# Selective state-space adapter gated by a top-2 mixture of eight experts

A Trainium2 kernel in raw Bass, and a series of changes to it. Each change is traced through the code, then its result is given.

The kernel handles 16 sequences of 512 tokens. For each it normalises `x`, projects down, runs a folded causal convolution and a 16-state selective scan, projects up, and multiplies the result by the SiLU of a top-2 mixture of eight experts before adding the residual. Beside the sync stream, which loads and stores, four engine streams each run a 16-step `sequence`: in it the scan and experts of sequence `s` are interleaved with the front jobs of `s + 1` and the back jobs of `s - 1`. Matmul results pass through eight PSUM banks, with `pM` shared by front and back jobs, `pF` alternating between expert jobs, and `pB`, `pC` and `pY` serving the scan. Ordering between the streams is by hand-counted semaphores, whose thresholds in `sequence` are computed from the sequence, the step and the job position.

## The inputs

The reference program's inputs, by name, type and shape:

~~~text
L0_attn_x: float32 [16, 512, 256]
L0_attn_W_down: float32 [256, 128]
L0_attn_b_down: float32 [128]
L0_attn_W_in: float32 [128, 512]
L0_attn_conv_w: float32 [256, 4]
L0_attn_conv_b: float32 [256]
L0_attn_W_x: float32 [256, 64]
L0_attn_W_dt: float32 [32, 256]
L0_attn_b_dt: float32 [256]
L0_attn_A_log: float32 [256, 16]
L0_attn_D_skip: float32 [256]
L0_attn_W_out: float32 [256, 128]
L0_attn_ln_g: float32 [128]
L0_attn_ln_b: float32 [128]
L0_attn_W_up: float32 [128, 256]
L0_attn_b_up: float32 [256]
L0_ffn_gate: float32 [256, 8]
L0_ffn_W1: float32 [8, 256, 512]
L0_ffn_b1: float32 [8, 512]
L0_ffn_W2: float32 [8, 512, 256]
L0_ffn_b2: float32 [8, 256]
~~~

## The kernel

This version passes the check below.

~~~python
from contextlib import ExitStack
import concourse.bass as bass
from concourse import mybir
ALU = mybir.AluOpType
ACT = mybir.ActivationFunctionType
AX = mybir.AxisListType
F32 = mybir.dt.float32
BF16 = mybir.dt.bfloat16
P = 128
NSEQ, L, D = 16, 512, 256
TT = L // P
KD = D // P
BD = 128
DIN = 256
NH = DIN // P
NST = 16
TAPS = 4
DTR = 32
E, HID = 8, 512
KH = HID // P
TOP_K = 2
EPS = 1e-5
LAG = 2
FRONT = ["T0", "T1", "G", "H", "V0", "V1", "Z0", "Z1", "GT", "X", "D0", "D1"]
FRONT_AT = {1: ["T0", "T1"], 2: ["G", "H"], 4: ["V0", "V1"], 5: ["Z0", "Z1"], 8: ["GT", "X"], 9: ["D0", "D1"]}
BACK = ["M", "MT", "S0", "S1"]
BACK_AT = {3: ["M"], 5: ["MT"], 6: ["S0", "S1"]}
def expert_jobs():
    steps = []
    for e in range(E):
        steps.append(([("gb", 0, 0), ("gb", 0, 1)] if e == 0 else []) + [("h", e, 0), ("h", e, 1)]
                     + ([("o", e - 1, 0)] if e else []))
        steps.append([("h", e, 2), ("h", e, 3)] + ([("o", e - 1, 1)] if e else []))
    steps[-1] += [("o", E - 1, 0), ("o", E - 1, 1)]
    return steps
EXPERT_STEPS = expert_jobs()
EXPERT_POS = {job: i for i, job in enumerate(j for step in EXPERT_STEPS for j in step)}
NFF = len(EXPERT_POS)
ACC_STEPS = 2 + E * TT
def build(nc, x, W_down, b_down, W_in, conv_w, conv_b, W_x, W_dt, b_dt, A_log, D_skip, W_out, ln_g, ln_b,
          W_up, b_up, gate, W1, b1, W2, b2, out):
    with ExitStack() as ctx:
        def sb(name, shape, dt=F32):
            return ctx.enter_context(nc.sbuf_tensor(name, shape, dt))
        def ps(name):
            return ctx.enter_context(nc.psum_tensor(name, [P, 512], F32))
        def sem(name):
            return ctx.enter_context(nc.semaphore(name))
        w_down = sb("w_down", [P, KD, BD])
        w_in = sb("w_in", [P, 2 * DIN])
        w_conv = sb("w_conv", [P, TAPS, DIN])
        w_x = sb("w_x", [P, NH, 2 * NST + DTR])
        w_dt = sb("w_dt", [64, DIN])
        w_out = sb("w_out", [P, NH, BD])
        w_up = sb("w_up", [P, D])
        w_up_g = sb("w_up_g", [P, D])
        w_gate = sb("w_gate", [P, KD, E])
        w1 = sb("w1", [P, E, KD, HID])
        w2 = sb("w2", [P, E, KH, D])
        b1_c = sb("b1_c", [P, E, KH])
        b2_r = sb("b2_r", [E, D])
        b_down_c = sb("b_down_c", [P, 1])
        conv_w_c = sb("conv_w_c", [P, NH, TAPS])
        conv_b_c = sb("conv_b_c", [P, NH])
        b_dt_c = sb("b_dt_c", [P, NH])
        a_log_c = sb("a_log_c", [P, NH, NST])
        a_exp = sb("a_exp", [P, NH, NST])
        a_neg = sb("a_neg", [P, NH, NST])
        d_skip_c = sb("d_skip_c", [P, NH])
        ln_g_c = sb("ln_g_c", [P, 1])
        ln_b_c = sb("ln_b_c", [P, 1])
        ln_b_wide = sb("ln_b_wide", [P, P])
        b_up_r = sb("b_up_r", [P, D])
        up_const = sb("up_const", [P, D])
        ident = sb("ident", [P, P])
        ones = sb("ones", [P, P])
        select = sb("select", [96, 2 * NST, P], BF16)
        lower = sb("lower", [P, E, E])
        eps_c = sb("eps_c", [P, 1])
        x_in = sb("x_in", [P, TT, D])
        ln_stats = sb("ln_stats", [P, TT, 6])
        ln_mv = sb("ln_mv", [P, TT, 2])
        ln_log = sb("ln_log", [P, TT])
        ln_rstd = sb("ln_rstd", [P, TT])
        xnT = sb("xnT", [P, 2, KD, L])
        logits = sb("logits", [P, TT, E])
        lmax = sb("lmax", [P, TT])
        lexp = sb("lexp", [P, TT, E])
        lsum = sb("lsum", [P, TT])
        linv = sb("linv", [P, TT])
        prob = sb("prob", [P, TT, E])
        above = sb("above", [P, TT, E, E])
        equal = sb("equal", [P, TT, E, E])
        rank = sb("rank", [P, TT, E])
        mask = sb("mask", [P, TT, E])
        picked = sb("picked", [P, TT, E])
        psum_k = sb("psum_k", [P, TT])
        pguard = sb("pguard", [P, TT])
        pinv = sb("pinv", [P, TT])
        gates = sb("gates", [P, 2, TT, E])
        gatesT = sb("gatesT", [E, L])
        h_pad = sb("h_pad", [P, TAPS - 1 + L])
        xz = sb("xz", [P, 2, 2 * NH, L])
        xdbl = sb("xdbl", [64, L])
        bc = sb("bc", [96, 2, L], BF16)
        bc_rest = sb("bc_rest", [32, L])
        bc_mid = sb("bc_mid", [32, L], BF16)
        dt_v = sb("dt_v", [P, NH, L])
        dt_m = sb("dt_m", [P, NH, L])
        dt = sb("dt", [P, 2, NH, L])
        u = sb("u", [P, 2, NH, L])
        decay = sb("decay", [P, 2, NH, L])
        drive = sb("drive", [P, NH, L])
        state = sb("state", [P, 2, NH, L])
        c_wide = sb("c_wide", [P, 2, L])
        skip = dt_m
        mix = dt_v[:, :, :].rearrange("p h (c d) -> p (h c) d", d=D)
        hT = sb("hT", [P, 2, KH, L])
        acc = sb("acc", [P, 2, TT, D])
        tap_diag = hT[:, 0, 0:2, :].rearrange("p a (b m) -> p (a b) m", b=4).rearrange("p (t h) m -> p t h m", h=NH)
        m_sb = dt_m[:, 0, :].rearrange("p (c m) -> p c m", c=TT)
        m_stats = sb("m_stats", [P, TT, 6])
        m_mv = sb("m_mv", [P, TT, 2])
        m_log = sb("m_log", [P, TT])
        m_rstd = sb("m_rstd", [P, TT])
        mnT = dt_m[:, 1, :]
        res = sb("res", [P, TT, D])
        pB = [ps("pB0"), ps("pB1")]
        pC = ps("pC")
        pY = [ps("pY0"), ps("pY1")]
        pF = [ps("pF0"), ps("pF1")]
        pM = ps("pM")
        w_ready = sem("w_ready")
        w_ffn_ready = sem("w_ffn_ready")
        x_loaded = sem("x_loaded")
        xres_loaded = sem("xres_loaded")
        stored = sem("stored")
        consts_base = sem("consts_base")
        consts_ready = sem("consts_ready")
        taps_diag = sem("taps_diag")
        taps_wide = sem("taps_wide")
        w_made = sem("w_made")
        lnb_wide = sem("lnb_wide")
        lnb_up = sem("lnb_up")
        a_exp_ready = sem("a_exp_ready")
        a_ready = sem("a_ready")
        stats_step = sem("stats_step")
        rstd_step = sem("rstd_step")
        xn_ready = sem("xn_ready")
        front_filled = sem("front_filled")
        front_drained = sem("front_drained")
        back_filled = sem("back_filled")
        back_drained = sem("back_drained")
        gate_step = sem("gate_step")
        gate_exp = sem("gate_exp")
        gates_ready = sem("gates_ready")
        pick_step = sem("pick_step")
        dve_passed = sem("dve_passed")
        pool_passed = sem("pool_passed")
        consts_pool = sem("consts_pool")
        silu_done = sem("silu_done")
        split_step = sem("split_step")
        bc_shifted = sem("bc_shifted")
        negabs_ready = sem("negabs_ready")
        dt_exp = sem("dt_exp")
        dt_ln = sem("dt_ln")
        onep_ready = sem("onep_ready")
        dt_rest = sem("dt_rest")
        dt_ready = sem("dt_ready")
        u_ready = sem("u_ready")
        b_wide_ready = sem("b_wide_ready")
        c_wide_ready = sem("c_wide_ready")
        c_copied = sem("c_copied")
        decay_ready = sem("decay_ready")
        drive_ready = sem("drive_ready")
        scanned = sem("scanned")
        seen_ready = sem("seen_ready")
        summed = sem("summed")
        y_read = sem("y_read")
        gated = sem("gated")
        m_stats_step = sem("m_stats_step")
        m_rstd_step = sem("m_rstd_step")
        mn_ready = sem("mn_ready")
        ffn_gate_ready = sem("ffn_gate_ready")
        mixed = sem("mixed")
        out_ready = sem("out_ready")
        ffn_filled = sem("ffn_filled")
        ffn_free = [sem("ffn_free0"), sem("ffn_free1")]
        relu_done = sem("relu_done")
        acc_step = sem("acc_step")
        def front_count(f, job):
            return f * len(FRONT) + FRONT.index(job) + 1
        def back_count(b, job):
            return b * len(BACK) + BACK.index(job) + 1
        x_v = x.rearrange("s (c p) d -> s p c d", p=P)
        out_v = out.rearrange("s (c p) d -> s p c d", p=P)
        def column(v, n):
            return v.rearrange("(c p) -> p c", p=P) if n > 1 else v.rearrange("(p c) -> p c", c=1)
        small_loads = [
            (w_down[:, :, :], W_down.rearrange("(k p) m -> p k m", p=P)),
            (w_in[:, :], W_in),
            (w_x[:, :, 0:2 * NST], W_x.rearrange("(k p) m -> p k m", p=P)[:, :, DTR:]),
            (w_x[:, :, 2 * NST:], W_x.rearrange("(k p) m -> p k m", p=P)[:, :, 0:DTR]),
            (w_dt[32:64, :], W_dt),
            (w_out[:, :, :], W_out.rearrange("(k p) m -> p k m", p=P)),
            (w_up[:, :], W_up),
            (w_gate[:, :, :], gate.rearrange("(k p) m -> p k m", p=P)),
            (b_down_c[:, :], column(b_down, 1)),
            (conv_w_c[:, :, :], conv_w.rearrange("(c p) k -> p c k", p=P)),
            (conv_b_c[:, :], column(conv_b, NH)),
            (b_dt_c[:, :], column(b_dt, NH)),
            (a_log_c[:, :, :], A_log.rearrange("(c p) n -> p c n", p=P)),
            (d_skip_c[:, :], column(D_skip, NH)),
            (ln_g_c[:, :], column(ln_g, 1)),
            (ln_b_c[:, :], column(ln_b, 1)),
            (b_up_r[:, :], b_up.partition_broadcast(P)),
        ]
        n_small = 16 * len(small_loads)
        block = ctx.enter_context(nc.Block())
        @block.sync
        def _(sp):
            def load_x(f):
                sp.wait_ge(front_filled, front_count(f - 1, "T1"))
                sp.dma_start(x_in[:, :, :], x_v[f]).then_inc(x_loaded, 16)
            def load_residual(b):
                sp.wait_ge(stored, 16 * b)
                sp.dma_start(res[:, :, :], x_v[b]).then_inc(xres_loaded, 16)
            def store(b):
                sp.wait_ge(out_ready, b + 1)
                sp.dma_start(out_v[b], res[:, :, :]).then_inc(stored, 16)
            sp.dma_start(x_in[:, :, :], x_v[0]).then_inc(x_loaded, 16)
            for dst, src in small_loads:
                with nc.allow_non_contiguous_dma(reason="bias columns, once"):
                    sp.dma_start(dst, src).then_inc(w_ready, 16)
            with nc.allow_non_contiguous_dma(reason="bias columns, once"):
                sp.dma_start(b1_c[:, :, :], b1.rearrange("e (c p) -> p e c", p=P)).then_inc(w_ffn_ready, 16)
            sp.dma_start(b2_r[:, :], b2).then_inc(w_ffn_ready, 16)
            for e in range(E):
                sp.dma_start(w1[:, e, :, :], W1[e].rearrange("(k p) h -> p k h", p=P)).then_inc(w_ffn_ready, 16)
                sp.dma_start(w2[:, e, :, :], W2[e].rearrange("(k p) d -> p k d", p=P)).then_inc(w_ffn_ready, 16)
            load_x(1)
            load_residual(0)
            load_x(2)
            store(0)
            with sp.Fori(1, NSEQ - 2) as s:
                load_residual(s)
                load_x(s + 2)
                store(s)
            for b in (NSEQ - 2, NSEQ - 1):
                load_residual(b)
                store(b)
            sp.wait_ge(stored, 16 * NSEQ)
        n_ffn = 16 * (2 + 2 * E)
        @block.tensor
        def _(pe):
            mm = nc.tensor.matmul
            def spread(s, q, n):
                g = s * NST + n
                if n == 0:
                    pe.wait_ge(split_step, 4 * (s + 1))
                    pe.wait_ge(bc_shifted, 2 * (s + 1))
                if n >= 2 or not isinstance(s, int) or s > 0:
                    pe.wait_ge(drive_ready, g - 1)
                mm(pB[n % 2][:, :], select[:, n, :], bc[:, q, :], start=True, stop=True).then_inc(b_wide_ready, 1)
                pe.wait_ge(c_copied, g)
                mm(pC[:, :], select[:, NST + n, :], bc[:, q, :], start=True, stop=True).then_inc(c_wide_ready, 1)
            def add_up(s, n):
                pe.wait_ge(seen_ready, s * NST + n + 1)
                if n == 0:
                    pe.wait_ge(y_read, s)
                for half in range(NH):
                    last = mm(pY[half][:, :], ident[:, :], state[:, n % 2, half, :],
                              start=(n == 0), stop=(n == NST - 1), skip_group_check=True)
                last.then_inc(summed, 1)
            def bank_free(front_done, back_done):
                if front_done is not None:
                    pe.wait_ge(front_drained, front_done)
                if back_done is not None:
                    pe.wait_ge(back_drained, back_done)
            def front_job(f, q, job, back_done):
                bank_free(front_count(f, job) - 1, back_done)
                if job in ("T0", "T1"):
                    pe.wait_ge(xn_ready, f + 1)
                    k = int(job[1])
                    for c in range(TT):
                        last = nc.tensor.transpose(pM[:, c * P:(c + 1) * P], x_in[:, c, k * P:(k + 1) * P], ident[:, :])
                elif job == "G":
                    for c in range(TT):
                        for k in range(KD):
                            last = mm(pM[:, c * E:(c + 1) * E], xnT[:, q, k, c * P:(c + 1) * P], w_gate[:, k, :],
                                      start=(k == 0), stop=(k == KD - 1))
                elif job == "H":
                    for k in range(KD):
                        last = mm(pM[:, :], w_down[:, k, :], xnT[:, q, k, :], start=(k == 0), stop=(k == KD - 1))
                elif job in ("V0", "V1"):
                    half = int(job[1])
                    for t in range(TAPS):
                        last = mm(pM[:, :], w_conv[:, t, half * P:(half + 1) * P], h_pad[:, t:t + L],
                                  start=(t == 0), stop=(t == TAPS - 1))
                elif job in ("Z0", "Z1"):
                    half = int(job[1])
                    last = mm(pM[:, :], w_in[:, DIN + half * P:DIN + (half + 1) * P], h_pad[:, TAPS - 1:],
                              start=True, stop=True)
                elif job == "GT":
                    pe.wait_ge(gates_ready, f + 1)
                    for c in range(TT):
                        last = nc.tensor.transpose(pM[0:E, c * P:(c + 1) * P], gates[:, q, c, :], ident[:, :])
                elif job == "X":
                    pe.wait_ge(silu_done, f + 1)
                    for k in range(NH):
                        last = mm(pM[0:64, :], w_x[:, k, :], xz[:, q, k, :], start=(k == 0), stop=(k == NH - 1))
                else:
                    half = int(job[1])
                    last = mm(pM[:, :], w_dt[32:64, half * P:(half + 1) * P], xdbl[32:64, :], start=True, stop=True)
                last.then_inc(front_filled, 1)
            def back_job(b, job, front_done):
                bank_free(front_done, None if job == BACK[0] else back_count(b, job) - 1)
                if job == "M":
                    pe.wait_ge(gated, b + 1)
                    for c in range(TT):
                        for k in range(NH):
                            last = mm(pM[:, c * BD:(c + 1) * BD], skip[:, k, c * P:(c + 1) * P], w_out[:, k, :],
                                      start=(k == 0), stop=(k == NH - 1))
                elif job == "MT":
                    pe.wait_ge(mn_ready, b + 1)
                    for c in range(TT):
                        last = nc.tensor.transpose(pM[:, c * P:(c + 1) * P], m_sb[:, c, :], ident[:, :])
                else:
                    j = int(job[1])
                    for c in range(2):
                        t = 2 * j + c
                        last = mm(pM[:, c * D:(c + 1) * D], mnT[:, t * P:(t + 1) * P], w_up_g[:, :],
                                  start=True, stop=True)
                last.then_inc(back_filled, 1)
            def expert_job(s, q, job):
                kind, e, i = job
                pos = EXPERT_POS[job]
                bank = pF[pos % 2]
                if pos >= 2 or not isinstance(s, int) or s > 0:
                    pe.wait_ge(ffn_free[pos % 2], s * (NFF // 2) + pos // 2)
                if kind == "gb":
                    for c in range(2):
                        t = 2 * i + c
                        last = mm(bank[:, c * D:(c + 1) * D], gatesT[:, t * P:(t + 1) * P], b2_r[:, :],
                                  start=True, stop=True)
                elif kind == "h":
                    for k in range(KD):
                        last = mm(bank[:, :], w1[:, e, k, i * P:(i + 1) * P], xnT[:, q, k, :],
                                  start=(k == 0), stop=(k == KD - 1))
                else:
                    pe.wait_ge(relu_done, s * E * KH + (e + 1) * KH)
                    for c in range(2):
                        t = 2 * i + c
                        for k in range(KH):
                            last = mm(bank[:, c * D:(c + 1) * D], hT[:, e % 2, k, t * P:(t + 1) * P], w2[:, e, k, :],
                                      start=(k == 0), stop=(k == KH - 1))
                last.then_inc(ffn_filled, 1)
            def sequence(s, q, first=False, last=False):
                f_done, b_done = (s + 1) * len(FRONT), None
                for n in range(NST):
                    spread(s, q, n)
                    if n >= LAG:
                        add_up(s, n - LAG)
                    elif not first:
                        add_up(s - 1, NST - LAG + n)
                    for job in EXPERT_STEPS[n]:
                        expert_job(s, q, job)
                    for job in [] if last else FRONT_AT.get(n, []):
                        front_job(s + 1, 1 - q, job, b_done)
                        f_done = f_done + 1
                    for job in [] if first else BACK_AT.get(n, []):
                        back_job(s - 1, job, f_done)
                        b_done = back_count(s - 1, job)
            pe.wait_ge(consts_base, 3)
            pe.wait_ge(taps_diag, TAPS * NH)
            for t in range(TAPS):
                for half in range(NH):
                    at = (t % 2) * DIN + half * P
                    last = mm(pF[t // 2][:, at:at + P], ones[:, :], tap_diag[:, t, half, :], start=True, stop=True)
                last.then_inc(taps_wide, 1)
            pe.wait_ge(lnb_wide, 1)
            pe.wait_ge(w_ready, n_small)
            mm(pM[:, 0:D], ln_b_wide[:, :], w_up[:, :], start=True, stop=True).then_inc(lnb_up, 1)
            pe.wait_ge(w_made, TAPS + 3)
            pe.wait_ge(consts_ready, 7)
            for job in FRONT:
                front_job(0, 0, job, None)
            pe.wait_ge(w_ffn_ready, n_ffn)
            sequence(0, 0, first=True)
            with pe.Fori(1, NSEQ - 1, 2) as s:
                sequence(s, 1)
                sequence(s + 1, 0)
            sequence(NSEQ - 1, 1, last=True)
            for n in range(NST - LAG, NST):
                add_up(NSEQ - 1, n)
            for job in BACK:
                back_job(NSEQ - 1, job, NSEQ * len(FRONT))
        @block.scalar
        def _(act):
            act_fn = nc.scalar.activation
            def c_copy(s, n):
                g = s * NST + n
                act.wait_ge(c_wide_ready, g + 1)
                if n >= 2 or not isinstance(s, int) or s > 0:
                    act.wait_ge(seen_ready, g - 1)
                nc.scalar.copy(c_wide[:, n % 2, :], pC[:, :]).then_inc(c_copied, 1)
            def decays(s, q, n):
                g = s * NST + n
                if n == 0:
                    act.wait_ge(dt_ready, s + 1)
                if n >= 2 or not isinstance(s, int) or s > 0:
                    act.wait_ge(scanned, g - 1)
                for half in range(NH):
                    last = act_fn(decay[:, n % 2, half, 1:], dt[:, q, half, 1:], ACT.Exp,
                                  scale=a_neg[:, half, n:n + 1])
                last.then_inc(decay_ready, 1)
            def hidden(s, job):
                kind, e, i = job
                if kind != "h":
                    return
                pos = EXPERT_POS[job]
                act.wait_ge(ffn_filled, s * NFF + pos + 1)
                act_fn(hT[:, e % 2, i, :], pF[pos % 2][:, :], ACT.Relu, bias=b1_c[:, e, i:i + 1]).then_inc(
                    ffn_free[pos % 2], 1)
                act.wait_ge(ffn_free[pos % 2], s * (NFF // 2) + pos // 2 + 1)
                act.sem_inc(relu_done, 1)
            def rstd(count, step, stats, mv, log, dst):
                act.wait_ge(stats, 2 * count)
                act_fn(log[:, :], mv[:, :, 1], ACT.Ln, bias=eps_c[:, :]).then_inc(step, 1)
                act.wait_ge(step, 2 * count - 1)
                act_fn(dst[:, :], log[:, :], ACT.Exp, scale=-0.5).then_inc(step, 1)
            def front_drain(f, q, job):
                act.wait_ge(front_filled, front_count(f, job))
                i = int(job[1]) if job[1:].isdigit() else 0
                if job[0] == "T":
                    ins = nc.scalar.copy(xnT[:, q, i, :], pM[:, :])
                elif job == "H":
                    ins = act_fn(h_pad[:, TAPS - 1:], pM[:, :], ACT.Identity, bias=b_down_c[:, :])
                elif job[0] == "V":
                    if job == "V0" and (not isinstance(f, int) or f > 1):
                        act.wait_ge(gated, f - 1)
                    ins = act_fn(xz[:, q, i, :], pM[:, :], ACT.Identity, bias=conv_b_c[:, i:i + 1])
                elif job[0] == "Z":
                    ins = nc.scalar.copy(xz[:, q, NH + i, :], pM[:, :])
                elif job == "GT":
                    ins = nc.scalar.copy(gatesT[:, :], pM[0:E, :])
                elif job == "X":
                    ins = nc.scalar.copy(xdbl[:, :], pM[0:64, :])
                else:
                    if not isinstance(f, int) or f > 1:
                        act.wait_ge(out_ready, f - 1)
                    ins = act_fn(dt_v[:, i, :], pM[:, :], ACT.Identity, bias=b_dt_c[:, i:i + 1])
                ins.then_inc(front_drained, 1)
            def silu_front(f, q):
                act.wait_ge(front_drained, front_count(f, "Z1"))
                act_fn(xz[:, q, :, :], xz[:, q, :, :], ACT.Silu).then_inc(silu_done, 1)
            def silu_experts(b, qb):
                act.wait_ge(acc_step, (b + 1) * ACC_STEPS)
                act_fn(acc[:, qb, :, :], acc[:, qb, :, :], ACT.Silu).then_inc(ffn_gate_ready, 1)
            def gate_exps(f):
                act.wait_ge(gate_step, 9 * f + 3)
                act_fn(lexp[:, :, :], lexp[:, :, :], ACT.Exp).then_inc(gate_exp, 1)
            def shift_parts(f, q):
                act.wait_ge(split_step, 4 * (f + 1))
                nc.scalar.copy(bc[32:64, q, :], bc_mid[:, :]).then_inc(bc_shifted, 1)
                nc.scalar.copy(bc[64:96, q, :], bc_rest[:, :]).then_inc(bc_shifted, 1)
            def dt_exps(f, q):
                act.wait_ge(negabs_ready, f + 1)
                act_fn(u[:, q, :, :], dt_m[:, :, :], ACT.Exp).then_inc(dt_exp, 1)
                act.wait_ge(dt_exp, f + 1)
                act_fn(dt[:, q, :, :], u[:, q, :, :], ACT.Ln, bias=1.0).then_inc(dt_ln, 1)
            def back_copy(b, job):
                act.wait_ge(back_filled, back_count(b, job))
                dst = m_sb[:, :, :] if job == "M" else mnT[:, :]
                src = pM[:, :].rearrange("p (c m) -> p c m", c=TT) if job == "M" else pM[:, :]
                nc.scalar.copy(dst, src).then_inc(back_drained, 1)
            def front_step(f, q, n):
                if n == 0:
                    rstd(f + 1, rstd_step, stats_step, ln_mv, ln_log, ln_rstd)
                if n == 3:
                    gate_exps(f)
                for job in FRONT_AT.get(n, []):
                    if job != "G":
                        front_drain(f, q, job)
                if n == 6:
                    silu_front(f, q)
                if n == 9:
                    shift_parts(f, q)
                if n == 11:
                    dt_exps(f, q)
            def back_step(b, qb, n):
                if n == 3:
                    back_copy(b, "M")
                if n == 4:
                    rstd(b + 1, m_rstd_step, m_stats_step, m_mv, m_log, m_rstd)
                if n == 5:
                    back_copy(b, "MT")
                if n == 6:
                    silu_experts(b, qb)
            def sequence(s, q, first=False, last=False):
                for n in range(NST):
                    c_copy(s, n)
                    decays(s, q, n)
                    for job in EXPERT_STEPS[n]:
                        hidden(s, job)
                    if not last:
                        front_step(s + 1, 1 - q, n)
                    if not first:
                        back_step(s - 1, 1 - q, n)
            act.wait_ge(w_ready, n_small)
            act_fn(a_exp[:, :, :], a_log_c[:, :, :], ACT.Exp).then_inc(a_exp_ready, 1)
            act.wait_ge(a_exp_ready, 1)
            nc.scalar.mul(a_neg[:, :, :], a_exp[:, :, :], -1.0).then_inc(a_ready, 1)
            act.wait_ge(a_ready, 1)
            act.wait_ge(consts_ready, 7)
            for n in range(NST):
                front_step(0, 0, n)
            act.wait_ge(w_ffn_ready, n_ffn)
            sequence(0, 0, first=True)
            with act.Fori(1, NSEQ - 1, 2) as s:
                sequence(s, 1)
                sequence(s + 1, 0)
            sequence(NSEQ - 1, 1, last=True)
            for n in range(NST):
                back_step(NSEQ - 1, 1, n)
        @block.vector
        def _(dve):
            tt, ts, stt = nc.vector.tensor_tensor, nc.vector.tensor_scalar, nc.vector.scalar_tensor_tensor
            def scan(s, q, n):
                g = s * NST + n
                dve.wait_ge(b_wide_ready, g + 1)
                if n == 0:
                    dve.wait_ge(u_ready, s + 1)
                dve.wait_ge(scanned, g)
                tt(drive[:, :, :], u[:, q, :, :],
                   pB[n % 2][:, :].unsqueeze(1).broadcast_to([P, NH, L]), ALU.mult).then_inc(drive_ready, 1)
                dve.wait_ge(drive_ready, g + 1)
                dve.wait_ge(decay_ready, g + 1)
                if n >= 2 or not isinstance(s, int) or s > 0:
                    dve.wait_ge(summed, g - 1)
                flat = "p h t -> p (h t)"
                nc.vector.tensor_tensor_scan(state[:, n % 2, :, :].rearrange(flat),
                                             decay[:, n % 2, :, :].rearrange(flat),
                                             drive[:, :, :].rearrange(flat),
                                             0.0, ALU.mult, ALU.add).then_inc(scanned, 1)
            def add_expert(s, q, job):
                kind, e, i = job
                if kind == "h":
                    return
                pos = EXPERT_POS[job]
                dve.wait_ge(ffn_filled, s * NFF + pos + 1)
                bank = pF[pos % 2][:, :].rearrange("p (c d) -> p c d", c=2)
                base = s * ACC_STEPS
                if kind == "gb":
                    nc.vector.tensor_copy(acc[:, q, 2 * i:2 * i + 2, :], bank).then_inc(acc_step, 1)
                    dve.wait_ge(acc_step, base + i + 1)
                    dve.sem_inc(ffn_free[pos % 2], 1)
                    return
                for c in range(2):
                    t = 2 * i + c
                    dve.wait_ge(acc_step, base + (2 if e == 0 else 2 + (e - 1) * TT + t + 1))
                    stt(acc[:, q, t, :], bank[:, c, :], gates[:, q, t, e:e + 1], acc[:, q, t, :],
                        ALU.mult, ALU.add).then_inc(acc_step, 1)
                dve.wait_ge(acc_step, base + 2 + e * TT + 2 * i + 2)
                dve.sem_inc(ffn_free[pos % 2], 1)
            def statistics(count, step, src, stats, mv):
                for c in range(TT):
                    last = nc.vector.bn_stats(stats[:, c, :], src[:, c, :])
                last.then_inc(step, 1)
                dve.wait_ge(step, 2 * count - 1)
                dve.sem_inc(dve_passed, 1)
                for c in range(TT):
                    last = nc.vector.bn_aggr(mv[:, c, :], stats[:, c, :])
                last.then_inc(step, 1)
                dve.wait_ge(step, 2 * count)
            def normalise(f):
                dve.wait_ge(rstd_step, 2 * (f + 1))
                for c in range(TT):
                    last = ts(x_in[:, c, :], x_in[:, c, :], ln_mv[:, c, 0:1], ln_rstd[:, c:c + 1],
                              ALU.subtract, ALU.mult)
                last.then_inc(xn_ready, 1)
            def wide(v):
                return v[:, :].unsqueeze(2).broadcast_to([P, TT, E])
            def read_logits(f):
                dve.wait_ge(front_filled, front_count(f, "G"))
                nc.vector.tensor_copy(logits[:, :, :], pM[:, 0:TT * E].rearrange("p (c e) -> p c e", c=TT)).then_inc(
                    front_drained, 1)
                dve.wait_ge(front_drained, front_count(f, "G"))
                dve.sem_inc(gate_step, 1)
            def route(f, q):
                count = 9 * f + 1
                def step(ins):
                    nonlocal count
                    ins.then_inc(gate_step, 1)
                    count = count + 1
                    dve.wait_ge(gate_step, count)
                step(nc.vector.tensor_reduce(lmax[:, :], logits[:, :, :], AX.X, ALU.max))
                step(tt(lexp[:, :, :], logits[:, :, :], wide(lmax), ALU.subtract))
                dve.wait_ge(gate_exp, f + 1)
                step(nc.vector.tensor_reduce(lsum[:, :], lexp[:, :, :], AX.X, ALU.add))
                step(nc.vector.reciprocal(linv[:, :], lsum[:, :]))
                step(tt(prob[:, :, :], lexp[:, :, :], wide(linv), ALU.mult))
                rows = prob[:, :, :].unsqueeze(2).broadcast_to([P, TT, E, E])
                cols = prob[:, :, :].unsqueeze(3).broadcast_to([P, TT, E, E])
                tt(above[:, :, :, :], rows, cols, ALU.is_gt)
                step(tt(equal[:, :, :, :], rows, cols, ALU.is_equal))
                low = lower[:, :, :].rearrange("p i j -> p (i j)").unsqueeze(1).broadcast_to([P, TT, E * E])
                flat = "p c i j -> p c (i j)"
                step(tt(equal[:, :, :, :].rearrange(flat), equal[:, :, :, :].rearrange(flat), low, ALU.mult))
                step(tt(above[:, :, :, :], above[:, :, :, :], equal[:, :, :, :], ALU.add))
                return count
            def pick(f, q):
                nc.vector.tensor_reduce(rank[:, :, :], above[:, :, :, :], AX.X, ALU.add).then_inc(pick_step, 1)
                dve.wait_ge(pick_step, 6 * f + 1)
                ts(mask[:, :, :], rank[:, :, :], float(TOP_K), None, ALU.is_lt).then_inc(pick_step, 1)
                dve.wait_ge(pick_step, 6 * f + 2)
                tt(picked[:, :, :], mask[:, :, :], prob[:, :, :], ALU.mult).then_inc(pick_step, 1)
                dve.wait_ge(pick_step, 6 * f + 3)
                nc.vector.tensor_reduce(psum_k[:, :], picked[:, :, :], AX.X, ALU.add).then_inc(pick_step, 1)
                dve.wait_ge(pick_step, 6 * f + 4)
                ts(pguard[:, :], psum_k[:, :], 1e-12, None, ALU.max).then_inc(pick_step, 1)
                dve.wait_ge(pick_step, 6 * f + 5)
                nc.vector.reciprocal(pinv[:, :], pguard[:, :]).then_inc(pick_step, 1)
                dve.wait_ge(pick_step, 6 * f + 6)
                tt(gates[:, q, :, :], picked[:, :, :], wide(pinv), ALU.mult).then_inc(gates_ready, 1)
            def front_step(f, q, n):
                if n == 0:
                    dve.wait_ge(x_loaded, 16 * (f + 1))
                    statistics(f + 1, stats_step, x_in, ln_stats, ln_mv)
                    normalise(f)
                if n == 2:
                    read_logits(f)
                if n == 3:
                    route(f, q)
                    pick(f, q)
                if n == 10:
                    dve.wait_ge(front_drained, front_count(f, "D1"))
                    if not isinstance(f, int) or f > 0:
                        dve.wait_ge(u_ready, f)
                    stt(dt_m[:, :, :], dt_v[:, :, :], -1.0, dt_v[:, :, :], ALU.mult, ALU.min).then_inc(
                        negabs_ready, 1)
                if n == 12:
                    dve.wait_ge(dt_exp, f + 1)
                    ts(dt_m[:, :, :], u[:, q, :, :], 1.0, 1.0, ALU.add, ALU.subtract).then_inc(onep_ready, 1)
                if n == 13:
                    dve.wait_ge(dt_rest, 2 * (f + 1))
                    stt(dt[:, q, :, :], dt_v[:, :, :], 0.0, dt_m[:, :, :], ALU.max, ALU.add).then_inc(dt_ready, 1)
            def back_step(b, qb, n):
                if n == 2:
                    dve.wait_ge(summed, NST * (b + 1))
                    for half in range(NH):
                        last = stt(skip[:, half, :], xz[:, qb, half, :], d_skip_c[:, half:half + 1],
                                   pY[half][:, :], ALU.mult, ALU.add)
                    last.then_inc(y_read, 1)
                if n == 4:
                    dve.wait_ge(back_drained, back_count(b, "M"))
                    statistics(b + 1, m_stats_step, m_sb, m_stats, m_mv)
                    dve.wait_ge(m_rstd_step, 2 * (b + 1))
                    for c in range(TT):
                        last = ts(m_sb[:, c, :], m_sb[:, c, :], m_mv[:, c, 0:1], m_rstd[:, c:c + 1],
                                  ALU.subtract, ALU.mult)
                    last.then_inc(mn_ready, 1)
                if n == 6:
                    for j in range(2):
                        dve.wait_ge(back_filled, back_count(b, f"S{j}"))
                        tt(mix[:, 2 * j:2 * j + 2, :], pM[:, :].rearrange("p (c d) -> p c d", c=2),
                           up_const[:, :].unsqueeze(1).broadcast_to([P, 2, D]), ALU.add).then_inc(back_drained, 1)
            def sequence(s, q, first=False, last=False):
                for n in range(NST):
                    if n == 2 and not first:
                        back_step(s - 1, 1 - q, n)
                    scan(s, q, n)
                    for job in EXPERT_STEPS[n]:
                        add_expert(s, q, job)
                    if not last:
                        front_step(s + 1, 1 - q, n)
                    if n != 2 and not first:
                        back_step(s - 1, 1 - q, n)
            nc.vector.memset(ones[:, :], 1.0).then_inc(consts_base, 1)
            nc.vector.memset(eps_c[:, :], EPS).then_inc(consts_base, 1)
            nc.vector.memset(h_pad[:, 0:TAPS - 1], 0.0)
            nc.vector.memset(decay[:, :, :, 0:1], 0.0).then_inc(consts_base, 1)
            dve.wait_ge(w_ready, n_small)
            dve.wait_ge(consts_base, 3)
            dve.wait_ge(consts_ready, 1)
            for t in range(TAPS):
                for half in range(NH):
                    ts(tap_diag[:, t, half, :], ident[:, :], conv_w_c[:, half, t:t + 1], None, ALU.mult).then_inc(
                        taps_diag, 1)
            ts(ln_b_wide[:, :], ones[:, :], ln_b_c[:, :], None, ALU.mult).then_inc(lnb_wide, 1)
            for t in range(TAPS):
                dve.wait_ge(taps_wide, 2 * (t // 2) + 2)
                at = (t % 2) * DIN
                tt(w_conv[:, t, :], w_in[:, 0:DIN], pF[t // 2][:, at:at + DIN], ALU.mult).then_inc(w_made, 1)
            dve.wait_ge(lnb_up, 1)
            tt(up_const[:, :], b_up_r[:, :], pM[:, 0:D], ALU.add).then_inc(w_made, 1)
            ts(w_up_g[:, :], w_up[:, :], ln_g_c[:, :], None, ALU.mult).then_inc(w_made, 1)
            dve.wait_ge(consts_ready, 7)
            dve.wait_ge(w_made, TAPS + 2)
            dve.sem_inc(w_made, 1)
            for n in range(NST):
                front_step(0, 0, n)
            sequence(0, 0, first=True)
            with dve.Fori(1, NSEQ - 1, 2) as s:
                sequence(s, 1)
                sequence(s + 1, 0)
            sequence(NSEQ - 1, 1, last=True)
            for n in range(NST):
                back_step(NSEQ - 1, 1, n)
        @block.gpsimd
        def _(pool):
            tt, copy = nc.gpsimd.tensor_tensor, nc.gpsimd.tensor_copy
            def see(s, n):
                g = s * NST + n
                pool.wait_ge(scanned, g + 1)
                pool.wait_ge(c_copied, g + 1)
                tt(state[:, n % 2, :, :], state[:, n % 2, :, :],
                   c_wide[:, n % 2, :].unsqueeze(1).broadcast_to([P, NH, L]), ALU.mult).then_inc(seen_ready, 1)
            def front_step(f, q, n):
                if n == 8:
                    pool.wait_ge(front_drained, front_count(f, "X"))
                    pool.sem_inc(pool_passed, 1)
                    copy(bc[0:32, q, :], xdbl[0:32, :]).then_inc(split_step, 1)
                    pool.wait_ge(split_step, 4 * f + 1)
                    tt(bc_rest[:, :], xdbl[0:32, :], bc[0:32, q, :], ALU.subtract).then_inc(split_step, 1)
                    pool.wait_ge(split_step, 4 * f + 2)
                    pool.sem_inc(pool_passed, 1)
                    copy(bc_mid[:, :], bc_rest[:, :]).then_inc(split_step, 1)
                    pool.wait_ge(split_step, 4 * f + 3)
                    tt(bc_rest[:, :], bc_rest[:, :], bc_mid[:, :], ALU.subtract).then_inc(split_step, 1)
                if n == 12:
                    pool.wait_ge(onep_ready, f + 1)
                    tt(dt_m[:, :, :], u[:, q, :, :], dt_m[:, :, :], ALU.subtract).then_inc(dt_rest, 1)
                    pool.wait_ge(dt_rest, 2 * f + 1)
                    pool.wait_ge(dt_ln, f + 1)
                    tt(dt_m[:, :, :], dt_m[:, :, :], dt[:, q, :, :], ALU.add).then_inc(dt_rest, 1)
                if n == 13:
                    pool.wait_ge(dt_ready, f + 1)
                    pool.wait_ge(silu_done, f + 1)
                    tt(u[:, q, :, :], dt[:, q, :, :], xz[:, q, 0:NH, :], ALU.mult).then_inc(u_ready, 1)
            def back_step(b, qb, n):
                if n == 2:
                    pool.wait_ge(y_read, b + 1)
                    tt(skip[:, :, :], skip[:, :, :], xz[:, qb, NH:, :], ALU.mult).then_inc(gated, 1)
                if n == 7:
                    pool.wait_ge(back_drained, back_count(b, "S1"))
                    pool.wait_ge(ffn_gate_ready, b + 1)
                    tt(mix, mix, acc[:, qb, :, :], ALU.mult).then_inc(mixed, 1)
                    pool.wait_ge(mixed, b + 1)
                    pool.wait_ge(xres_loaded, 16 * (b + 1))
                    tt(res[:, :, :], res[:, :, :], mix, ALU.add).then_inc(out_ready, 1)
            def sequence(s, q, first=False, last=False):
                for n in range(NST):
                    see(s, n)
                    if not last:
                        front_step(s + 1, 1 - q, n)
                    if not first:
                        back_step(s - 1, 1 - q, n)
            nc.gpsimd.memset(ident[:, :], 0.0).then_inc(consts_pool, 1)
            nc.gpsimd.memset(select[:, :, :], 0.0).then_inc(consts_pool, 1)
            nc.gpsimd.memset(lower[:, :, :], 1.0).then_inc(consts_pool, 1)
            pool.wait_ge(consts_pool, 3)
            nc.gpsimd.affine_select(out=ident[:, :], in_=ident[:, :], compare_op=ALU.not_equal, fill=1.0, base=0,
                                    pattern=[[-1, P]], channel_multiplier=1).then_inc(consts_ready, 1)
            pool.wait_ge(consts_ready, 1)
            pool.sem_inc(consts_ready, 1)
            for part in range(3):
                pool.wait_ge(consts_ready, 2 + part)
                nc.gpsimd.affine_select(out=select[:, :, :], in_=select[:, :, :], compare_op=ALU.not_equal, fill=1.0,
                                        base=-32 * part, pattern=[[-1, 2 * NST], [0, P]],
                                        channel_multiplier=1).then_inc(consts_ready, 1)
            nc.gpsimd.affine_select(out=lower[:, :, :], in_=lower[:, :, :], compare_op=ALU.is_gt, fill=0.0, base=0,
                                    pattern=[[1, E], [-1, E]], channel_multiplier=0).then_inc(consts_ready, 1)
            pool.wait_ge(consts_ready, 6)
            pool.sem_inc(consts_ready, 1)
            for n in range(NST):
                front_step(0, 0, n)
            sequence(0, 0, first=True)
            with pool.Fori(1, NSEQ - 1, 2) as s:
                sequence(s, 1)
                sequence(s + 1, 0)
            sequence(NSEQ - 1, 1, last=True)
            for n in range(NST):
                back_step(NSEQ - 1, 1, n)
_INS = ["L0_attn_x", "L0_attn_W_down", "L0_attn_b_down", "L0_attn_W_in", "L0_attn_conv_w", "L0_attn_conv_b",
        "L0_attn_W_x", "L0_attn_W_dt", "L0_attn_b_dt", "L0_attn_A_log", "L0_attn_D_skip", "L0_attn_W_out",
        "L0_attn_ln_g", "L0_attn_ln_b", "L0_attn_W_up", "L0_attn_b_up", "L0_ffn_gate", "L0_ffn_W1", "L0_ffn_b1",
        "L0_ffn_W2", "L0_ffn_b2"]
def kernel(**inputs):
    import numpy as _np
    import concourse.bacc as _bacc
    from concourse import mybir as _mybir
    from concourse.bass_utils import run_bass_kernel_spmd as _run
    nc = _bacc.Bacc("TRN2", target_bir_lowering=False, num_devices=1)
    arrays, args = {}, []
    for name in _INS:
        a = _np.ascontiguousarray(inputs[name])
        arrays[f"in_{name}_dram"] = a
        args.append(nc.dram_tensor(f"in_{name}_dram", a.shape, _mybir.dt.from_np(a.dtype), kind="ExternalInput").ap())
    args.append(nc.dram_tensor("out_0_dram", (NSEQ, L, D), _mybir.dt.from_np(_np.dtype("float32")),
                               kind="ExternalOutput").ap())
    build(nc, *args)
    r = _run(nc, [arrays], core_ids=[0])
    return r.results[0]["out_0_dram"]
~~~

## The check

Each version is built for the chip and then run in the instruction-level simulator with its race detector on. The run must end, and the outputs must be finite and agree with the reference within bounds. A version can fail by a data race (a PSUM bank conflict among them), a semaphore race, a deadlock, NaN or inf, wrong values, a read of memory that it has not written, or a refusal by the build. The simulator fills memory that was never written with NaN and refuses most reads of bytes that still belong to an earlier tile.

## Change 1, to the kernel above

~~~diff
--- before.py
+++ after.py
@@ -273,10 +273,8 @@
                               start=(n == 0), stop=(n == NST - 1), skip_group_check=True)
                 last.then_inc(summed, 1)
             def bank_free(front_done, back_done):
-                if front_done is not None:
-                    pe.wait_ge(front_drained, front_done)
-                if back_done is not None:
-                    pe.wait_ge(back_drained, back_done)
+                pe.wait_ge(front_drained, front_done)
+                pe.wait_ge(back_drained, back_done)
             def front_job(f, q, job, back_done):
                 bank_free(front_count(f, job) - 1, back_done)
                 if job in ("T0", "T1"):
@@ -314,7 +312,7 @@
                     last = mm(pM[:, :], w_dt[32:64, half * P:(half + 1) * P], xdbl[32:64, :], start=True, stop=True)
                 last.then_inc(front_filled, 1)
             def back_job(b, job, front_done):
-                bank_free(front_done, None if job == BACK[0] else back_count(b, job) - 1)
+                bank_free(front_done, back_count(b, job) - 1)
                 if job == "M":
                     pe.wait_ge(gated, b + 1)
                     for c in range(TT):
@@ -356,22 +354,22 @@
                                       start=(k == 0), stop=(k == KH - 1))
                 last.then_inc(ffn_filled, 1)
             def sequence(s, q, first=False, last=False):
-                f_done, b_done = (s + 1) * len(FRONT), None
+                f_done, b_done = (s + 1) * len(FRONT), 0 if first else (s - 1) * len(BACK)
                 for n in range(NST):
                     spread(s, q, n)
+                    for job in EXPERT_STEPS[n]:
+                        expert_job(s, q, job)
                     if n >= LAG:
                         add_up(s, n - LAG)
                     elif not first:
                         add_up(s - 1, NST - LAG + n)
-                    for job in EXPERT_STEPS[n]:
-                        expert_job(s, q, job)
                     for job in [] if last else FRONT_AT.get(n, []):
                         front_job(s + 1, 1 - q, job, b_done)
                         f_done = f_done + 1
                     for job in [] if first else BACK_AT.get(n, []):
                         back_job(s - 1, job, f_done)
-                        b_done = back_count(s - 1, job)
-            pe.wait_ge(consts_base, 3)
+                        b_done = b_done + 1
+            pe.wait_ge(consts_base, 4)
             pe.wait_ge(taps_diag, TAPS * NH)
             for t in range(TAPS):
                 for half in range(NH):
@@ -384,7 +382,7 @@
             pe.wait_ge(w_made, TAPS + 3)
             pe.wait_ge(consts_ready, 7)
             for job in FRONT:
-                front_job(0, 0, job, None)
+                front_job(0, 0, job, 0)
             pe.wait_ge(w_ffn_ready, n_ffn)
             sequence(0, 0, first=True)
             with pe.Fori(1, NSEQ - 1, 2) as s:
@@ -661,20 +659,19 @@
                                   ALU.subtract, ALU.mult)
                     last.then_inc(mn_ready, 1)
                 if n == 6:
+                    dve.wait_ge(out_ready, b)
                     for j in range(2):
                         dve.wait_ge(back_filled, back_count(b, f"S{j}"))
                         tt(mix[:, 2 * j:2 * j + 2, :], pM[:, :].rearrange("p (c d) -> p c d", c=2),
                            up_const[:, :].unsqueeze(1).broadcast_to([P, 2, D]), ALU.add).then_inc(back_drained, 1)
             def sequence(s, q, first=False, last=False):
                 for n in range(NST):
-                    if n == 2 and not first:
-                        back_step(s - 1, 1 - q, n)
                     scan(s, q, n)
                     for job in EXPERT_STEPS[n]:
                         add_expert(s, q, job)
                     if not last:
                         front_step(s + 1, 1 - q, n)
-                    if n != 2 and not first:
+                    if not first:
                         back_step(s - 1, 1 - q, n)
             nc.vector.memset(ones[:, :], 1.0).then_inc(consts_base, 1)
             nc.vector.memset(eps_c[:, :], EPS).then_inc(consts_base, 1)
@@ -689,7 +686,7 @@
                         taps_diag, 1)
             ts(ln_b_wide[:, :], ones[:, :], ln_b_c[:, :], None, ALU.mult).then_inc(lnb_wide, 1)
             for t in range(TAPS):
-                dve.wait_ge(taps_wide, 2 * (t // 2) + 2)
+                dve.wait_ge(taps_wide, t + 1)
                 at = (t % 2) * DIN
                 tt(w_conv[:, t, :], w_in[:, 0:DIN], pF[t // 2][:, at:at + DIN], ALU.mult).then_inc(w_made, 1)
             dve.wait_ge(lnb_up, 1)
@@ -763,6 +760,7 @@
             nc.gpsimd.affine_select(out=ident[:, :], in_=ident[:, :], compare_op=ALU.not_equal, fill=1.0, base=0,
                                     pattern=[[-1, P]], channel_multiplier=1).then_inc(consts_ready, 1)
             pool.wait_ge(consts_ready, 1)
+            pool.sem_inc(consts_base, 1)
             pool.sem_inc(consts_ready, 1)
             for part in range(3):
                 pool.wait_ge(consts_ready, 2 + part)
~~~

The change makes the `bank_free` waits unconditional, moves `expert_job` ahead of `add_up` and vector `back_step` after `scan` at every step, and alters the `consts_base`, `taps_wide` and `out_ready` synchronisation. Two things are to be checked: whether `scan` at step 2 can get its `summed` count before `back_step` raises `y_read`, and whether `expert_job` can get `ffn_free` before that step's `add_up`.

At step 2, `scan` waits for `summed` at 16s + 1, supplied by `add_up(s, 0)`. That `add_up` waits for `y_read` at s, raised by the vector engine's `back_step` for `s - 1`, now queued behind the same scan. From sequence 1 this circle closes.

In step 15, ("o", 7, 1) at position 49 waits for `ffn_free[1]` at 25s + 24. The last of those is the release of position 47 by `add_expert`, behind a scan that waits for `summed` at 16s + 14. `add_up(s, 13)` supplies that, and it now follows ("o", 7, 1). This circle closes in sequence 0.

Set-up comes before both. `consts_base` now has four increments: three vector memsets and `pool.sem_inc(consts_base, 1)`. The tensor engine waits for 4, but `dve.wait_ge(consts_base, 3)` is unchanged. It can be met by all three memsets, or by two and gpsimd, whose increment follows only waits for gpsimd's own `consts_pool` and `consts_ready` increments. That is a semaphore race. It also precedes the early `taps_wide` reads of `pF`, because `taps_diag` rises only behind this vector wait.

Verdict: it fails with a semaphore race.

Result: the version failed with a semaphore race.

~~~text
SemaphoreRace: DVE (I-3839) waits for semaphore $105 consts_base >= 3, which can be met by DVE (I-3833) (incremented it to 1), DVE (I-3834) (incremented it to 2), DVE (I-3836) (incremented it to 3) and also by DVE (I-3833) (incremented it to 1), DVE (I-3834) (incremented it to 2), Pool (I-5545) (incremented it to 4): on hardware the wait may pass after either.
~~~

## Change 2, to the kernel above

~~~diff
--- before.py
+++ after.py
@@ -356,9 +356,11 @@
                                       start=(k == 0), stop=(k == KH - 1))
                 last.then_inc(ffn_filled, 1)
             def sequence(s, q, first=False, last=False):
-                f_done, b_done = (s + 1) * len(FRONT), None
+                f_done, b_done = (s + 1) * len(FRONT), 0 if first else (s - 1) * len(BACK)
                 for n in range(NST):
                     spread(s, q, n)
+                    for job in EXPERT_STEPS[n]:
+                        expert_job(s, q, job)
                     if n >= LAG:
                         add_up(s, n - LAG)
                     elif not first:
@@ -370,8 +372,8 @@
                         f_done = f_done + 1
                     for job in [] if first else BACK_AT.get(n, []):
                         back_job(s - 1, job, f_done)
-                        b_done = back_count(s - 1, job)
-            pe.wait_ge(consts_base, 3)
+                        b_done = b_done + 1
+            pe.wait_ge(consts_base, 4)
             pe.wait_ge(taps_diag, TAPS * NH)
             for t in range(TAPS):
                 for half in range(NH):
@@ -384,7 +386,7 @@
             pe.wait_ge(w_made, TAPS + 3)
             pe.wait_ge(consts_ready, 7)
             for job in FRONT:
-                front_job(0, 0, job, None)
+                front_job(0, 0, job, 0)
             pe.wait_ge(w_ffn_ready, n_ffn)
             sequence(0, 0, first=True)
             with pe.Fori(1, NSEQ - 1, 2) as s:
@@ -661,6 +663,7 @@
                                   ALU.subtract, ALU.mult)
                     last.then_inc(mn_ready, 1)
                 if n == 6:
+                    dve.wait_ge(out_ready, b)
                     for j in range(2):
                         dve.wait_ge(back_filled, back_count(b, f"S{j}"))
                         tt(mix[:, 2 * j:2 * j + 2, :], pM[:, :].rearrange("p (c d) -> p c d", c=2),
@@ -689,7 +692,7 @@
                         taps_diag, 1)
             ts(ln_b_wide[:, :], ones[:, :], ln_b_c[:, :], None, ALU.mult).then_inc(lnb_wide, 1)
             for t in range(TAPS):
-                dve.wait_ge(taps_wide, 2 * (t // 2) + 2)
+                dve.wait_ge(taps_wide, t + 1)
                 at = (t % 2) * DIN
                 tt(w_conv[:, t, :], w_in[:, 0:DIN], pF[t // 2][:, at:at + DIN], ALU.mult).then_inc(w_made, 1)
             dve.wait_ge(lnb_up, 1)
@@ -763,6 +766,7 @@
             nc.gpsimd.affine_select(out=ident[:, :], in_=ident[:, :], compare_op=ALU.not_equal, fill=1.0, base=0,
                                     pattern=[[-1, P]], channel_multiplier=1).then_inc(consts_ready, 1)
             pool.wait_ge(consts_ready, 1)
+            pool.sem_inc(consts_base, 1)
             pool.sem_inc(consts_ready, 1)
             for part in range(3):
                 pool.wait_ge(consts_ready, 2 + part)
~~~

The change adds an `expert_job` loop ahead of `add_up`, makes `b_done` a running count, adds an `out_ready` wait, adds a gpsimd increment of `consts_base`, and lowers some `taps_wide` thresholds. Two things are to be checked: whether each read of a `pF` bank for `w_conv` is clear of the tensor engine's writes, and whether the `expert_job` sequence agrees with `EXPERT_POS`, `ffn_filled` and `ffn_free`.

The tensor engine raises `taps_wide` once per tap; taps 0 and 1 share `pF[0]`, taps 2 and 3 share `pF[1]`. With `t + 1`, the product for t = 0 may read columns 0 to 255 of `pF[0]` while tap 1 is written to columns 256 to 511. The Trainium skill's page "PSUM — Partial Sum Buffer" counts this as a collision whatever the columns, so this place is not clear.

`EXPERT_POS` gives each job one position, and `NFF` is 50. The loop is added while the one behind `add_up` stays, so a sequence raises `ffn_filled` 100 times. In sequence 0 the repeated ("gb", 0, 0) overwrites `pF[0]` without any `ffn_free` wait. The counts disagree here too.

Both faults come after an earlier line. `consts_base` has three vector increments and now `pool.sem_inc(consts_base, 1)`. The tensor engine waits for all 4, yet `dve.wait_ge(consts_base, 3)` remains: three memsets satisfy it, and so do `ones`, `eps_c` and gpsimd. Gpsimd waits for nothing from the vector engine there. The tap matmuls need `taps_diag`, raised behind this wait, so the semaphore race comes first.

Verdict: it fails with a semaphore race.

Result: the version failed with a semaphore race.

~~~text
SemaphoreRace: DVE (I-4881) waits for semaphore $105 consts_base >= 3, which can be met by DVE (I-4875) (incremented it to 1), DVE (I-4876) (incremented it to 2), DVE (I-4878) (incremented it to 3) and also by DVE (I-4875) (incremented it to 1), DVE (I-4876) (incremented it to 2), Pool (I-6587) (incremented it to 4): on hardware the wait may pass after either.
~~~

## Change 3, to the kernel above

~~~diff
--- before.py
+++ after.py
@@ -273,10 +273,8 @@
                               start=(n == 0), stop=(n == NST - 1), skip_group_check=True)
                 last.then_inc(summed, 1)
             def bank_free(front_done, back_done):
-                if front_done is not None:
-                    pe.wait_ge(front_drained, front_done)
-                if back_done is not None:
-                    pe.wait_ge(back_drained, back_done)
+                pe.wait_ge(front_drained, front_done)
+                pe.wait_ge(back_drained, back_done)
             def front_job(f, q, job, back_done):
                 bank_free(front_count(f, job) - 1, back_done)
                 if job in ("T0", "T1"):
@@ -314,7 +312,7 @@
                     last = mm(pM[:, :], w_dt[32:64, half * P:(half + 1) * P], xdbl[32:64, :], start=True, stop=True)
                 last.then_inc(front_filled, 1)
             def back_job(b, job, front_done):
-                bank_free(front_done, None if job == BACK[0] else back_count(b, job) - 1)
+                bank_free(front_done, back_count(b, job) - 1)
                 if job == "M":
                     pe.wait_ge(gated, b + 1)
                     for c in range(TT):
@@ -356,7 +354,7 @@
                                       start=(k == 0), stop=(k == KH - 1))
                 last.then_inc(ffn_filled, 1)
             def sequence(s, q, first=False, last=False):
-                f_done, b_done = (s + 1) * len(FRONT), None
+                f_done, b_done = (s + 1) * len(FRONT), 0 if first else (s - 1) * len(BACK)
                 for n in range(NST):
                     spread(s, q, n)
                     if n >= LAG:
@@ -384,7 +382,7 @@
             pe.wait_ge(w_made, TAPS + 3)
             pe.wait_ge(consts_ready, 7)
             for job in FRONT:
-                front_job(0, 0, job, None)
+                front_job(0, 0, job, 0)
             pe.wait_ge(w_ffn_ready, n_ffn)
             sequence(0, 0, first=True)
             with pe.Fori(1, NSEQ - 1, 2) as s:
@@ -661,6 +659,7 @@
                                   ALU.subtract, ALU.mult)
                     last.then_inc(mn_ready, 1)
                 if n == 6:
+                    dve.wait_ge(out_ready, b)
                     for j in range(2):
                         dve.wait_ge(back_filled, back_count(b, f"S{j}"))
                         tt(mix[:, 2 * j:2 * j + 2, :], pM[:, :].rearrange("p (c d) -> p c d", c=2),
~~~

The change makes both `bank_free` waits unconditional, starts `b_done` at the count of earlier back jobs, and has the vector engine wait for `out_ready` before writing `mix`. Two things are to be checked: whether every `back_drained` count that `front_job` and `back_job` now wait for is reached without their own progress, and whether `out_ready` can reach `b` before the vector engine's step 6.

`back_done` is 0 for the front jobs of set-up and of sequence 0, so those waits pass at once. In sequence s, `b_done` starts at 4(s - 1), which is `back_count(s - 2, "S1")`; for s = 1 it is 0. From s = 2 on, the tensor engine already waited for this count at `GT` in step 8 of sequence s - 1. Job `M` asks for the same 4(s - 1). The closing `M` of back 15 asks for 60, given by the vector engine in step 6 of sequence 15 after an `S1` fill that the tensor engine has issued earlier. No wait needs a later tensor instruction.

`out_ready` reaches b in gpsimd's step 7 of sequence b. For b from 1 to 14, the scalar engine's `D0` drain in step 9 of sequence b waits for that same count, and the vector engine's step 10 waits for `front_drained` through `D1`. It is therefore met before step 6 of sequence b + 1. For b = 0 the threshold is 0. For b = 15, gpsimd needs `back_drained` 60, `ffn_gate_ready` 15 and `xres_loaded` 240, none of which waits for the vector engine's closing steps.

Verdict: it passes the check.

Result: the version passed the check.
